# A change to a kernel

A Trainium2 kernel in raw Bass. Each change is traced through the code before it is run; then its result is given, and at the end why.

## The inputs

From the reference program:

~~~python
kernel_name = 'mk_rec_standalone_d1_rec_r8_16dac0'
~~~

The reference program's inputs, by name, type and shape:

~~~text
r_keys: float32 [512, 1024, 64]
r_queries: float32 [512, 64]
L0_rec_W_att: float32 [64, 64]
L0_rec_gru_Wx: float32 [64, 192]
L0_rec_gru_Wh: float32 [64, 192]
L0_rec_gru_b_in: float32 [192]
L0_rec_gru_b_rec: float32 [192]
L0_rec_agru_Wx: float32 [64, 128]
L0_rec_agru_Wh: float32 [64, 128]
L0_rec_agru_b: float32 [128]
~~~

## The kernel

This version passes the check below. Parts that the changes do not touch are left out, as marked.

~~~python
from contextlib import ExitStack
import concourse.bass as bass
from concourse import mybir
F32 = mybir.dt.float32
BF16 = mybir.dt.bfloat16
ALU = mybir.AluOpType
ACT = mybir.ActivationFunctionType
AX_X = mybir.AxisListType.X
P = 128
CHUNK = 4
BODY = 2 * CHUNK
def recurrent_attention_kernel(nc, keys_t, queries_t, weight_columns, bias_columns, agru_b_row, out):
    n_chunks, _, chunk_cols = keys_t.shape
    U = weight_columns.shape[0]
    COLS = chunk_cols // CHUNK
    T = n_chunks * CHUNK
    GC = COLS // 2
    GROUPS = (0, 1)
    HALVES = P // U
    TM = T // P
    BM = HALVES * COLS // P
    assert HALVES == 2 and GC == P and T % BODY == 0
    BODIES = T // BODY
    ROW0 = BODY
    PAIRS, ONES = 32 // BODY, 16 // BODY
    outs_dram = nc.dram_tensor("gru_outputs", (BODIES, 2, P, CHUNK, COLS), F32).ap()
    logits_dram = nc.dram_tensor("logits", (T + ROW0, HALVES, COLS), F32).ap()
    attn_dram = nc.dram_tensor("attention", (HALVES, T, COLS), F32).ap()
# ... lines 29 to 31 left out
    with ExitStack() as ctx:
        def sb(name, shape, dtype=F32):
            return ctx.enter_context(nc.sbuf_tensor(name, shape, dtype))
        def bank(name):
            return ctx.enter_context(nc.psum_tensor(name, [P, 512], F32))
        def sem(name):
            return ctx.enter_context(nc.semaphore(name))
        def sems(name):
            return [sem(f"{name}_{'ab'[g]}") for g in GROUPS]
        weights = sb("weights", [P, 11, U])
        GX_Z, GX_R, GX_H, GH_Z, GH_R, GH_H, AX_R, AX_C, AH_R, AH_C, ATT = range(11)
        BIASES = 6
        B_R, B_Z, B_RH, B_XH, B_AR, B_AC = range(BIASES)
# ... lines 45 to 56 left out
        r_gate = sb("r_gate", [P, 2, GC])
        z_gate = sb("z_gate", [P, 2, GC])
        z_rest = sb("z_rest", [P, 2, GC])
        gated = sb("gated", [P, 2, GC])
        kept = sb("kept", [P, 2, GC])
# ... lines 62 to 67 left out
        attn_rest = sb("attn_rest", [P, 2, COLS])
        a_new = sb("a_new", [P, 2, COLS])
        a_kept = sb("a_kept", [P, 2, COLS])
        state = sb("state", [P, 2, COLS])
        r_bank = [bank(f"r_bank_{'ab'[g]}") for g in GROUPS]
        z_bank = [bank(f"z_bank_{'ab'[g]}") for g in GROUPS]
        c_bank = [bank(f"c_bank_{'ab'[g]}") for g in GROUPS]
# ... lines 75 to 80 left out
        x_loaded = [sem("x_loaded_0"), sem("x_loaded_1")]
        x_used = sem("x_used")
        h_ready, r_summed, rh_summed, z_summed = sems("h_ready"), sems("r_summed"), sems("rh_summed"), sems("z_summed")
        x_summed = sems("x_summed")
        r_ready, z_ready, zr_ready = sems("r_ready"), sems("z_ready"), sems("z_rest_ready")
        gated_ready, cand_ready, new_ready = sems("gated_ready"), sems("cand_ready"), sems("new_ready")
        kept_ready, prod_ready = sems("kept_ready"), sems("prod_ready")
        outs_stored = [sem("outs_stored_0"), sem("outs_stored_1")]
        logits_summed, logits_copied, logits_stored = sem("logits_summed"), sem("logits_copied"), sem("logits_stored")
# ... lines 90 to 92 left out
        back, back_copied, back_copied_late = sem("back"), sem("back_copied"), sem("back_copied_late")
        attn_stored = [sem("attn_stored_first"), sem("attn_stored_rest")]
        a_loaded = [sem("a_loaded_0"), sem("a_loaded_1")]
        ax_summed, ar_summed, rc_summed = sems("ax_summed"), sems("ar_summed"), sems("rc_summed")
        ar_ready, rest_ready = sems("ar_ready"), sem("rest_ready")
        agated_ready, acand_ready, anew_ready = sems("agated_ready"), sems("acand_ready"), sems("anew_ready")
        s_ready, akept_ready = sems("s_ready"), sems("akept_ready")
        out_stored, table_loaded = sem("out_stored"), sem("table_loaded")
        def gcols(g):
            return slice(g * GC, (g + 1) * GC)
        def lanes(half):
            return slice(half * U, (half + 1) * U)
        def h_at(s):
            s = s % BODY
            return h[:, s // CHUNK, s % CHUNK, :]
        def x_at(s):
            s = s % BODY
            return x[:, s // CHUNK, s % CHUNK, :]
        def attn_at(s):
            return attn[:, s // CHUNK, s % CHUNK, :]
        N_WEIGHT_DMAS = HALVES + 1
        N_TURN = TM * BM
        PER_COPY = 4
        N_COPY = N_TURN // PER_COPY
        assert TM == 2 * PER_COPY and BM == 4
        def turn_bank(n):
            return (r_bank + z_bank)[n % 4]
        block = ctx.enter_context(nc.Block())
        @block.sync
        def _(sp):
            def load_x(dram, k, b):
                for half in range(HALVES):
                    rows = lanes(half)
                    src = (dram[k, b, rows] if isinstance(k, int)
                           else dram[bass.ds(k, 1), b, rows].rearrange("a p s c -> (a p) s c"))
                    sp.dma_start(x[lanes(1 - half), b], src).then_inc(x_loaded[b], 16)
            def store_outs(k, b):
                for g in GROUPS:
                    sp.wait_ge(h_ready[g], k * BODY + (CHUNK * (b + 1) + 1))
                dst = (outs_dram[k, b] if isinstance(k, int)
                       else outs_dram[bass.ds(k, 1), b].rearrange("a p s c -> (a p) s c"))
                sp.dma_start(dst, h[:, b]).then_inc(outs_stored[b], 16)
            def store_logits(k):
                sp.wait_ge(logits_copied, k * BODY + BODY)
                for half in range(HALVES):
                    dst = (logit_bodies[k, half] if isinstance(k, int)
                           else logit_bodies[bass.ds(k, 1), half].rearrange("a i c -> (a i) c"))
                    sp.dma_start(dst, logit_rows[half * U:half * U + BODY, :]).then_inc(logits_stored, 16)
            def load_attn(k, b):
                for half in range(HALVES):
                    src = (attn_bodies[k, b, half].rearrange("(a s) c -> a s c", a=1) if isinstance(k, int)
                           else attn_bodies[bass.ds(k, 1), b, half])
                    sp.dma_start(attn[lanes(half), b],
                                 src.broadcast_to((U, CHUNK, COLS))).then_inc(a_loaded[b], 16)
# ... lines 147 to 162 left out
            with sp.Fori(0, BODIES - 1) as k:
# ... lines 164 to 167 left out
                store_logits(k)
            sp.wait_ge(x_loaded[0], 32 * BODIES)
            sp.sem_inc(x_loaded[0], 32)
            def load_rows(m0, m1, part):
                for half in range(HALVES):
                    sp.dma_start(time_rows[:, m0:m1, half * COLS:(half + 1) * COLS],
                                 logits_dram[ROW0 + m0 * P:ROW0 + m1 * P, half].rearrange("(m p) c -> p m c", p=P)
                                 ).then_inc(rows_loaded[part], 16)
            EARLY = (ROW0 + (TM - 1) * P) // BODY
            sp.wait_ge(logits_stored, 32 * (EARLY + 1))
# ... lines 178 to 181 left out
            store_logits(BODIES)
            sp.wait_ge(logits_stored, 32 * (BODIES + 2))
            load_rows(TM - 1, TM, 1)
            for b in range(2):
                sp.wait_ge(outs_stored[b], 16 * (BODIES + 1))
            sp.wait_ge(x_used, T)
            sp.wait_ge(x_summed[0], T + 1)
            for b in range(2):
                load_x(outs_dram, 0, b)
            for half in range(HALVES):
                sp.wait_ge(back_copied, (half + 1) * BM // HALVES)
                sp.wait_ge(back_copied_late, (half + 1) * BM // HALVES)
                for m0, m1, part in ((0, 1, 0), (1, TM, 1)):
                    sp.dma_start(attn_dram[half, m0 * P:m1 * P].rearrange("(m p) c -> p m c", p=P),
                                 time_rows[:, m0:m1, half * COLS:(half + 1) * COLS]).then_inc(attn_stored[part], 16)
            sp.wait_ge(attn_stored[0], 16 * HALVES)
            for b in range(2):
                load_attn(0, b)
            sp.wait_ge(attn_stored[1], 16 * HALVES)
            with sp.Fori(0, BODIES - 1) as k:
                for b in range(2):
                    sp.wait_ge(x_used, k * BODY + (T + CHUNK * (b + 1)))
                    load_x(outs_dram, k + 1, b)
                    for g in GROUPS:
                        sp.wait_ge(anew_ready[g], k * BODY + (CHUNK * (b + 1) + 1))
                    sp.wait_ge(rest_ready, k * BODY + (CHUNK * (b + 1) + 1))
                    load_attn(k + 1, b)
            sp.wait_ge(x_loaded[0], 32 * (2 * BODIES + 1))
            sp.sem_inc(x_loaded[0], 32)
            for g in GROUPS:
                sp.wait_ge(s_ready[g], T + 1)
            sp.dma_start(out, state[:, (T - 1) % 2, :]).then_inc(out_stored, 16)
            sp.wait_ge(out_stored, 16)
        @block.gpsimd
        def _(pool):
            nc.gpsimd.memset(ident[:], 0.0).then_inc(id_zeroed, 1)
            pool.wait_ge(id_zeroed, 1)
            nc.gpsimd.affine_select(out=ident[:], in_=ident[:], compare_op=ALU.not_equal, fill=1.0, base=0,
                                    pattern=[[-1, P]], channel_multiplier=1).then_inc(id_ready, 1)
            for g in GROUPS:
                pool.sem_inc(kept_ready[g], 1)
                pool.sem_inc(prod_ready[g], 1)
                nc.gpsimd.memset(a_kept[:, 1, gcols(g)], 0.0).then_inc(akept_ready[g], 1)
            pool.wait_ge(qw_ready, 1)
            def product(s, g):
                nc.gpsimd.tensor_tensor(prod[:, (s - 1) % BODY, gcols(g)], h_at(s - 1)[:, gcols(g)], qw[:, gcols(g)],
                                        ALU.mult).then_inc(prod_ready[g], 1)
            with pool.Fori(0, T, BODY) as t0:
                for s in range(BODY):
                    due = t0 + (s + 2)
                    if s % 4 == 0:
                        summed = t0 + (s + 5)
                    for g in GROUPS:
                        pool.wait_ge(z_ready[g], due)
                        nc.gpsimd.tensor_tensor(kept[:, g], z_gate[:, g], h_at(s - 1)[:, gcols(g)],
                                                ALU.mult).then_inc(kept_ready[g], 1)
                        if g == 0 and s % 4 == 0:
                            pool.wait_ge(logits_summed, summed)
                        product(s, g)
            for g in GROUPS:
                pool.wait_ge(h_ready[g], T + 1)
                product(BODY, g)
            with pool.Fori(0, T, BODY) as t0:
                soon = t0 + 1
                for s in range(BODY):
                    due, soon = soon, t0 + (s + 2)
                    for g in GROUPS:
                        pool.wait_ge(anew_ready[g], due)
                        nc.gpsimd.tensor_tensor(state[:, (s - 1) % 2, gcols(g)], a_new[:, (s - 1) % 2, gcols(g)],
                                                a_kept[:, (s - 1) % 2, gcols(g)], ALU.add).then_inc(s_ready[g], 1)
                        pool.wait_ge(s_ready[g], due)
                        if g == 0:
                            pool.wait_ge(rest_ready, soon)
                        nc.gpsimd.tensor_tensor(a_kept[:, s % 2, gcols(g)], attn_rest[:, s % 2, gcols(g)],
                                                state[:, (s - 1) % 2, gcols(g)], ALU.mult).then_inc(akept_ready[g], 1)
            for g in GROUPS:
                pool.wait_ge(anew_ready[g], T + 1)
                pool.wait_ge(akept_ready[g], T + 1)
                nc.gpsimd.tensor_tensor(state[:, (T - 1) % 2, gcols(g)], a_new[:, (T - 1) % 2, gcols(g)],
                                        a_kept[:, (T - 1) % 2, gcols(g)], ALU.add).then_inc(s_ready[g], 1)
        @block.scalar
        def _(act):
            for g in GROUPS:
                for q in (r_ready[g], z_ready[g], zr_ready[g], ar_ready[g]):
                    act.sem_inc(q, 1)
            act.sem_inc(rest_ready, 1)
            act.wait_ge(consts_ready, 3)
            nc.scalar.activation(r_gate[:, 0, 0:1], prod[:, BODY - 2, 0:1], ACT.Sigmoid).then_inc(table_loaded, 1)
            act.wait_ge(table_loaded, 1)
            def copy_logits(t0):
                act.wait_ge(logits_summed, t0 + (BODY + 2))
                act.wait_ge(logits_stored, t0 * PAIRS + 32)
                nc.scalar.activation(logit_rows[:], logit_bank[:, 0:COLS], ACT.Copy).then_inc(logits_copied, BODY)
            with act.Fori(0, T, BODY) as t0:
                for s in range(BODY):
                    if s == 2:
                        copy_logits(t0)
                    due = t0 + (s + 2)
                    for g in GROUPS:
                        act.wait_ge(r_summed[g], due)
                        nc.scalar.activation(r_gate[:, g], r_bank[g][:, 0:GC], ACT.Sigmoid).then_inc(r_ready[g], 1)
                        act.wait_ge(z_summed[g], due)
                        nc.scalar.activation(z_gate[:, g], z_bank[g][:, 0:GC], ACT.Sigmoid).then_inc(z_ready[g], 1)
                        nc.scalar.activation(z_rest[:, g], z_bank[g][:, 0:GC], ACT.Sigmoid,
                                             scale=-1.0).then_inc(zr_ready[g], 1)
            copy_logits(T)
            for m in range(BM):
                act.wait_ge(stat_ready, m + 1)
                nc.scalar.activation(batch_rows[:, m], batch_rows[:, m], ACT.Exp, bias=softmax_stat[:, 1, m:m + 1],
                                     accum_out=softmax_stat[:, 2, m:m + 1]).then_inc(exp_ready, 1)
            nc.scalar.activation(r_gate[:, 0, 0:1], prod[:, BODY - 2, 0:1], ACT.Sigmoid).then_inc(table_loaded, 1)
            act.wait_ge(table_loaded, 2)
            for m in range(BM):
                act.wait_ge(back, 2 * m + 2)
                nc.scalar.activation(time_rows[:, PER_COPY:, m * P:(m + 1) * P],
                                     turn_bank(2 * m + 1)[:].rearrange("p (k c) -> p k c", k=PER_COPY),
                                     ACT.Copy).then_inc(back_copied_late, 1)
            with act.Fori(0, T, BODY) as t0:
                pairs = t0 * PAIRS + 32
                for s in range(BODY):
                    due = t0 + (s + 2)
                    if s % CHUNK == 0:
                        act.wait_ge(a_loaded[s // CHUNK], pairs)
                    nc.scalar.activation(attn_rest[:, s % 2], attn_at(s), ACT.Copy, bias=1.0,
                                         scale=-1.0).then_inc(rest_ready, 1)
                    for g in GROUPS:
                        act.wait_ge(ar_summed[g], due)
                        nc.scalar.activation(r_gate[:, g], r_bank[g][:, 0:GC], ACT.Sigmoid).then_inc(ar_ready[g], 1)
        @block.vector
        def _(dve):
            nc.vector.memset(bias_w[:], 0.0).then_inc(split_done, 1)
            nc.vector.memset(ones[:], 1.0).then_inc(consts_ready, 1)
# ... lines 314 to 320 left out
            nc.vector.tensor_copy(bias_sum[:, B_RH], bias_raw[:, 5])
            nc.vector.tensor_copy(bias_sum[:, B_XH], bias_raw[:, 2]).then_inc(split_done, 1)
            dve.wait_ge(split_done, 2)
            nc.vector.tensor_copy(bias_part[:, 0], bias_sum[:]).then_inc(split_done, 1)
# ... lines 325 to 332 left out
            dve.wait_ge(qw_summed, 1)
            nc.vector.tensor_copy(qw[:], logit_bank[:, 0:COLS]).then_inc(qw_ready, 1)
            for g in GROUPS:
                for q in (gated_ready[g], cand_ready[g], new_ready[g], agated_ready[g], acand_ready[g]):
                    dve.sem_inc(q, 1)
                nc.vector.memset(h_at(-1)[:, gcols(g)], 0.0).then_inc(h_ready[g], 1)
                nc.vector.memset(a_new[:, 1, gcols(g)], 0.0).then_inc(anew_ready[g], 1)
            def vec_parts(g):
                return vec_bank[:, g * GC:(g + 1) * GC], vec_bank[:, (2 + g) * GC:(3 + g) * GC]
            def gru_gated(due, s, g):
                dve.wait_ge(r_ready[g], due)
                dve.wait_ge(rh_summed[g], due)
                nc.vector.tensor_tensor(gated[:, g], c_bank[g][:, 0:GC], r_gate[:, g], ALU.mult).then_inc(gated_ready[g], 1)
            def gru_cand(due, s, g):
                cand, new = vec_parts(g)
                dve.wait_ge(gated_ready[g], due)
                nc.vector.tensor_tensor(cand, c_bank[g][:, GC:2 * GC], gated[:, g], ALU.add).then_inc(cand_ready[g], 1)
            def gru_new(due, s, g):
                cand, new = vec_parts(g)
                dve.wait_ge(cand_ready[g], due)
                dve.wait_ge(zr_ready[g], due)
                nc.vector.scalar_tensor_tensor(new, cand, 0.0, z_rest[:, g], ALU.max, ALU.mult).then_inc(new_ready[g], 1)
            def gru_h(due, stored, s, g):
                cand, new = vec_parts(g)
                dve.wait_ge(new_ready[g], due)
                dve.wait_ge(kept_ready[g], due)
                if g == 0 and s % CHUNK == 0:
                    dve.wait_ge(outs_stored[s // CHUNK], stored)
                nc.vector.tensor_tensor(h_at(s)[:, gcols(g)], new, kept[:, g], ALU.add).then_inc(h_ready[g], 1)
            with dve.Fori(0, T, BODY) as t0:
                stored = t0 * ONES + 16
                for s in range(BODY):
                    due = t0 + (s + 2)
                    for g in GROUPS:
                        gru_gated(due, s, g)
                    for g in GROUPS:
                        gru_cand(due, s, g)
                    for g in GROUPS:
                        gru_new(due, s, g)
                    for g in GROUPS:
                        gru_h(due, stored, s, g)
            for n in range(N_COPY):
                part, m = n // BM, n % BM
# ... lines 376 to 378 left out
                if part == 1:
# ... lines 380 to 382 left out
                    nc.vector.tensor_scalar(softmax_stat[:, 1, m:m + 1], softmax_stat[:, 0, m:m + 1], -1.0, None,
                                            ALU.mult).then_inc(stat_ready, 1)
            for m in range(BM):
                dve.wait_ge(exp_ready, m + 1)
                nc.vector.reciprocal(softmax_stat[:, 3, m:m + 1], softmax_stat[:, 2, m:m + 1]).then_inc(stat_ready, 1)
                dve.wait_ge(stat_ready, BM + m + 1)
                nc.vector.tensor_scalar(batch_rows[:, m], batch_rows[:, m], softmax_stat[:, 3, m:m + 1], None,
                                        ALU.mult).then_inc(probs_ready, 1)
            for m in range(BM):
                dve.wait_ge(back, 2 * m + 1)
# ... lines 393 to 395 left out
            def agru_gated(due, s, g):
                dve.wait_ge(ar_ready[g], due)
                dve.wait_ge(rc_summed[g], due)
                nc.vector.tensor_tensor(gated[:, g], c_bank[g][:, 0:GC], r_gate[:, g],
                                        ALU.mult).then_inc(agated_ready[g], 1)
            def agru_cand(due, s, g):
                cand, _ = vec_parts(g)
                dve.wait_ge(agated_ready[g], due)
                nc.vector.tensor_tensor(cand, z_bank[g][:, 0:GC], gated[:, g], ALU.add).then_inc(acand_ready[g], 1)
            def agru_new(due, pairs, s, g):
                cand, _ = vec_parts(g)
                dve.wait_ge(acand_ready[g], due)
                if g == 0 and s % CHUNK == 0:
                    dve.wait_ge(a_loaded[s // CHUNK], pairs)
                nc.vector.scalar_tensor_tensor(a_new[:, s % 2, gcols(g)], cand, 0.0, attn_at(s)[:, gcols(g)],
                                               ALU.max, ALU.mult).then_inc(anew_ready[g], 1)
            with dve.Fori(0, T, BODY) as t0:
                pairs = t0 * PAIRS + 32
                for s in range(BODY):
                    due = t0 + (s + 2)
                    for g in GROUPS:
                        agru_gated(due, s, g)
                    for g in GROUPS:
                        agru_cand(due, s, g)
                    for g in GROUPS:
                        agru_new(due, pairs, s, g)
        @block.tensor
        def _(pe):
            def own(dst, w, moving, start, stop):
                for half in range(HALVES):
                    last = nc.tensor.matmul(dst[lanes(half)], weights[lanes(half), w], moving[lanes(half)],
                                            start=start, stop=stop, skip_group_check=True)
                return last
            def from_x(dst, w, moving):
                for half in range(HALVES):
                    last = nc.tensor.matmul(dst[lanes(half)], weights[lanes(1 - half), w], moving[lanes(1 - half)],
                                            start=True, stop=False, skip_group_check=True)
                return last
            def add_bias(dst, part, stop=False):
                for half in range(HALVES):
                    last = nc.tensor.matmul(dst[lanes(half)], bias_w[lanes(1 - half), part], ones[lanes(1 - half)],
                                            start=False, stop=stop, skip_group_check=True)
                return last
            def alone():
                pe.wait_ge(consts_ready, 3)
            counts = [pe.alloc_register(f"pe_count_{i}") for i in range(4)]
            def count(i, base, more):
                pe.reg_add(counts[i], base, more)
                return counts[i]
            pe.wait_ge(w_loaded, 16 * N_WEIGHT_DMAS)
            own(logit_bank[:, 0:COLS], ATT, q_t[:], True, True).then_inc(qw_summed, 1)
            for g in GROUPS:
                for q in (r_summed[g], rh_summed[g], z_summed[g], ar_summed[g], rc_summed[g]):
                    pe.sem_inc(q, 1)
            pe.wait_ge(qw_ready, 1)
            pe.sem_inc(logits_summed, BODY)
            pe.wait_ge(consts_ready, 3)
            pe.wait_ge(bias_loaded, 16 * 3 * HALVES)
            def gru_x_r(g, s):
                from_x(r_bank[g][:, 0:GC], GX_R, x_at(s)[:, gcols(g)])
                add_bias(r_bank[g][:, 0:GC], B_R)
            def gru_x_z(g, s):
                from_x(z_bank[g][:, 0:GC], GX_Z, x_at(s)[:, gcols(g)])
                add_bias(z_bank[g][:, 0:GC], B_Z)
            def gru_x_h(g, s):
                last = from_x(c_bank[g][:, GC:2 * GC], GX_H, x_at(s)[:, gcols(g)])
                add_bias(c_bank[g][:, GC:2 * GC], B_XH)
                add_bias(c_bank[g][:, 0:GC], B_RH).then_inc(x_summed[g], 1)
                return last
            def logit(i, g, last):
                for half in range(HALVES):
                    mm = nc.tensor.matmul(logit_bank[lanes(half), gcols(g)],
                                          row_sum[lanes(half), BODY - 1 - i:BODY - 1 - i + U],
                                          prod[lanes(half), i, gcols(g)],
                                          start=(i == 0 and g == 0), stop=last, skip_group_check=True)
                return mm
            pe.wait_ge(x_loaded[0], 32)
            gru_x_r(0, 0)
            gru_x_z(0, 0)
            gru_x_h(0, 0)
            with pe.Fori(0, T, BODY) as t0:
                soon, full = count(0, t0, 1), count(2, t0, BODY)
                for s in range(BODY):
                    due, soon = soon, count((s + 1) % 2, t0, s + 2)
                    for g in GROUPS:
                        hs = h_at(s - 1)[:, gcols(g)]
                        o, n, due_o = 1 - g, s + g, (due, soon)[g]
                        alone()
                        pe.wait_ge(h_ready[g], due)
                        pe.wait_ge(x_summed[g], due)
                        own(r_bank[g][:, 0:GC], GH_R, hs, False, True).then_inc(r_summed[g], 1)
                        next_chunk = g == 1 and n % CHUNK == 0
                        if next_chunk:
                            loads = count(3, t0 * PAIRS, (n // BODY + 1) * 32)
                        alone()
                        if next_chunk:
                            pe.wait_ge(x_loaded[n // CHUNK % 2], loads)
                        pe.wait_ge(r_ready[o], due_o)
                        gru_x_r(o, n)
                        own(c_bank[g][:, 0:GC], GH_H, hs, False, True).then_inc(rh_summed[g], 1)
                        alone()
                        pe.wait_ge(zr_ready[o], due_o)
                        gru_x_z(o, n)
                        own(z_bank[g][:, 0:GC], GH_Z, hs, False, True).then_inc(z_summed[g], 1)
                        alone()
                        pe.wait_ge(cand_ready[o], due_o)
                        last = gru_x_h(o, n)
                        if g == 0 and s % CHUNK == CHUNK - 1:
                            last.then_inc(x_used, CHUNK)
                        alone()
                        pe.wait_ge(prod_ready[g], due)
# ... lines 507 to 515 left out
                    mm = logit(i, g, i == BODY - 1)
                mm.then_inc(logits_summed, 1)
            pe.wait_ge(id_ready, 1)
            pe.wait_ge(x_summed[0], T + 1)
            for g in GROUPS:
                pe.wait_ge(zr_ready[g], T + 1)
            for n in range(N_COPY):
                part, m = n // BM, n % BM
                if m == 0:
                    pe.wait_ge(rows_loaded[part], 16 * HALVES)
                if n >= 4:
                    pe.wait_ge(turned_copied, n - 3)
                for k in range(PER_COPY):
                    last = nc.tensor.transpose(turn_bank(n)[:, k * P:(k + 1) * P],
                                               time_rows[:, part * PER_COPY + k, m * P:(m + 1) * P], ident[:])
                last.then_inc(turned, 1)
            for n in range(N_COPY):
                m, part = n // 2, n % 2
                pe.wait_ge(probs_ready, m + 1)
                if n >= 4:
                    pe.wait_ge((back_copied, back_copied_late)[part], m - 1)
                for k in range(PER_COPY):
                    last = nc.tensor.transpose(turn_bank(n)[:, k * P:(k + 1) * P],
                                               batch_rows[:, m, (part * PER_COPY + k) * P:(part * PER_COPY + k + 1) * P],
                                               ident[:])
                last.then_inc(back, 1)
            pe.wait_ge(back_copied, BM)
            pe.wait_ge(back_copied_late, BM)
            def agru_x_r(g, s):
                from_x(r_bank[g][:, 0:GC], AX_R, x_at(s)[:, gcols(g)])
                add_bias(r_bank[g][:, 0:GC], B_AR).then_inc(ax_summed[g], 1)
            def agru_x_c(g, s):
                last = from_x(z_bank[g][:, 0:GC], AX_C, x_at(s)[:, gcols(g)])
                add_bias(z_bank[g][:, 0:GC], B_AC, True).then_inc(ax_summed[g], 1)
                return last
            def from_kept(g, s):
                return a_kept[:, (s - 1) % 2, gcols(g)]
            pe.wait_ge(x_loaded[0], 32 * (BODIES + 2))
            agru_x_r(0, 0)
            agru_x_c(0, 0)
            pe.wait_ge(akept_ready[0], 1)
            own(c_bank[0][:, 0:GC], AH_C, from_kept(0, 0), True, False)
            pe.wait_ge(ax_summed[0], 2)
            own(r_bank[0][:, 0:GC], AH_R, from_kept(0, 0), False, False)
            with pe.Fori(0, T, BODY) as t0:
                soon = count(0, t0, 1)
                for s in range(BODY):
                    due, soon = soon, count((s + 1) % 2, t0, s + 2)
                    for g in GROUPS:
                        ns = a_new[:, (s - 1) % 2, gcols(g)]
                        o, n, due_o = 1 - g, s + g, (due, soon)[g]
                        twice = count(2, t0 * 2, 2 * (n + 1))
                        alone()
                        pe.wait_ge(anew_ready[g], due)
                        own(r_bank[g][:, 0:GC], AH_R, ns, False, True).then_inc(ar_summed[g], 1)
                        next_chunk = g == 1 and n % CHUNK == 0
                        if next_chunk:
                            loads = count(3, t0 * PAIRS, 32 * (BODIES + 1 + 2 * (n // BODY)))
                        alone()
                        if next_chunk:
                            pe.wait_ge(x_loaded[n // CHUNK % 2], loads)
                        pe.wait_ge(ar_ready[o], due_o)
                        agru_x_r(o, n)
                        own(c_bank[g][:, 0:GC], AH_C, ns, False, True).then_inc(rc_summed[g], 1)
                        alone()
                        pe.wait_ge(acand_ready[o], due_o)
                        last = agru_x_c(o, n)
                        if g == 0 and s % CHUNK == CHUNK - 1:
                            last.then_inc(x_used, CHUNK)
                        alone()
                        pe.wait_ge(akept_ready[o], due_o)
                        own(c_bank[o][:, 0:GC], AH_C, from_kept(o, n), True, False)
                        alone()
                        pe.wait_ge(ax_summed[o], twice)
                        own(r_bank[o][:, 0:GC], AH_R, from_kept(o, n), False, False)
def kernel(r_keys, r_queries, L0_rec_W_att, L0_rec_gru_Wx, L0_rec_gru_Wh, L0_rec_gru_b_in, L0_rec_gru_b_rec,
           L0_rec_agru_Wx, L0_rec_agru_Wh, L0_rec_agru_b):
    import numpy as np
    import concourse.bacc as bacc
    from concourse.bass_utils import run_bass_kernel_spmd
    B, T, E = r_keys.shape
    half = B // 2
    keys = np.asarray(r_keys).reshape(2, half, T // CHUNK, CHUNK, E)
    arrays = {
        "keys_t": keys.transpose(2, 0, 4, 3, 1).reshape(T // CHUNK, 2 * E, CHUNK * half),
        "queries_t": np.asarray(r_queries).reshape(2, half, -1).transpose(0, 2, 1).reshape(-1, half),
        "weight_columns": np.concatenate([np.asarray(w) for w in (
            L0_rec_gru_Wx, L0_rec_gru_Wh, L0_rec_agru_Wx, L0_rec_agru_Wh, np.asarray(L0_rec_W_att).T)], axis=1),
        "bias_columns": np.concatenate([np.asarray(b).reshape(-1, E) for b in (
            L0_rec_gru_b_in, L0_rec_gru_b_rec, L0_rec_agru_b)]).T,
        "agru_b_row": np.tile(np.asarray(L0_rec_agru_b).reshape(1, 2, 1, E), (1, 1, 2, 1)).reshape(1, 2, 2 * E),
    }
    arrays = {k: np.ascontiguousarray(v) for k, v in arrays.items()}
    nc = bacc.Bacc("TRN2", target_bir_lowering=False, num_devices=1)
    args = [nc.dram_tensor(f"in_{k}", v.shape, F32, kind="ExternalInput").ap() for k, v in arrays.items()]
    out = nc.dram_tensor("out_state", (2 * E, half), F32, kind="ExternalOutput").ap()
    recurrent_attention_kernel(nc, *args, out)
    r = run_bass_kernel_spmd(nc, [{f"in_{k}": v for k, v in arrays.items()}], core_ids=[0])
    state = r.results[0]["out_state"]
    return np.ascontiguousarray(state.reshape(2, E, half).transpose(0, 2, 1).reshape(B, E))
~~~

## The check

Each version is built for the chip and then run in the instruction-level simulator with its race detector on. The run must end, and the outputs must be finite and agree with the reference within bounds. A version can fail by a data race, a semaphore race, a deadlock, NaN or inf, wrong values, a read of memory that it has not written, or a refusal by the build. The simulator fills memory that was never written with NaN and refuses most reads of bytes that still belong to an earlier tile.

## Change 1, to the kernel above

~~~diff
--- before.py
+++ after.py
@@ -38,6 +38,9 @@
             return ctx.enter_context(nc.semaphore(name))
         def sems(name):
             return [sem(f"{name}_{'ab'[g]}") for g in GROUPS]
+        PARTS = ((0, slice(0, GC // 2)), (1, slice(GC // 2, GC)))
+        def part_sems(name):
+            return [[sem(f"{name}_{'ab'[g]}{part}") for part, _ in PARTS] for g in GROUPS]
         weights = sb("weights", [P, 11, U])
         GX_Z, GX_R, GX_H, GH_Z, GH_R, GH_H, AX_R, AX_C, AH_R, AH_C, ATT = range(11)
         BIASES = 6
@@ -81,9 +84,10 @@
         x_loaded = [sem("x_loaded_0"), sem("x_loaded_1")]
         x_used = sem("x_used")
         h_ready, r_summed, rh_summed, z_summed = sems("h_ready"), sems("r_summed"), sems("rh_summed"), sems("z_summed")
-        x_summed = sems("x_summed")
+        xr_summed, xz_summed, brh_summed, xh_summed = (
+            sems(name) for name in ("xr_summed", "xz_summed", "brh_summed", "xh_summed"))
         r_ready, z_ready, zr_ready = sems("r_ready"), sems("z_ready"), sems("z_rest_ready")
-        gated_ready, cand_ready, new_ready = sems("gated_ready"), sems("cand_ready"), sems("new_ready")
+        gated_ready, cand_ready, new_ready = part_sems("gated_ready"), part_sems("cand_ready"), part_sems("new_ready")
         kept_ready, prod_ready = sems("kept_ready"), sems("prod_ready")
         outs_stored = [sem("outs_stored_0"), sem("outs_stored_1")]
         logits_summed, logits_copied, logits_stored = sem("logits_summed"), sem("logits_copied"), sem("logits_stored")
@@ -93,13 +97,18 @@
         back, back_copied, back_copied_late = sem("back"), sem("back_copied"), sem("back_copied_late")
         attn_stored = [sem("attn_stored_first"), sem("attn_stored_rest")]
         a_loaded = [sem("a_loaded_0"), sem("a_loaded_1")]
-        ax_summed, ar_summed, rc_summed = sems("ax_summed"), sems("ar_summed"), sems("rc_summed")
+        axr_summed, axc_summed, ar_summed, rc_summed = (
+            sems(name) for name in ("axr_summed", "axc_summed", "ar_summed", "rc_summed"))
         ar_ready, rest_ready = sems("ar_ready"), sem("rest_ready")
-        agated_ready, acand_ready, anew_ready = sems("agated_ready"), sems("acand_ready"), sems("anew_ready")
+        agated_ready, acand_ready, anew_ready = part_sems("agated_ready"), part_sems("acand_ready"), sems("anew_ready")
         s_ready, akept_ready = sems("s_ready"), sems("akept_ready")
         out_stored, table_loaded = sem("out_stored"), sem("table_loaded")
         def gcols(g):
             return slice(g * GC, (g + 1) * GC)
+        def hid_part(g):
+            return c_bank[g][:, 0:GC]
+        def inp_part(g):
+            return c_bank[g][:, GC:2 * GC]
         def lanes(half):
             return slice(half * U, (half + 1) * U)
         def h_at(s):
@@ -185,7 +194,7 @@
             for b in range(2):
                 sp.wait_ge(outs_stored[b], 16 * (BODIES + 1))
             sp.wait_ge(x_used, T)
-            sp.wait_ge(x_summed[0], T + 1)
+            sp.wait_ge(xh_summed[0], T + 2)
             for b in range(2):
                 load_x(outs_dram, 0, b)
             for half in range(HALVES):
@@ -206,8 +215,9 @@
                         sp.wait_ge(anew_ready[g], k * BODY + (CHUNK * (b + 1) + 1))
                     sp.wait_ge(rest_ready, k * BODY + (CHUNK * (b + 1) + 1))
                     load_attn(k + 1, b)
-            sp.wait_ge(x_loaded[0], 32 * (2 * BODIES + 1))
-            sp.sem_inc(x_loaded[0], 32)
+            for loaded, count in ((x_loaded[0], 2 * BODIES + 1), (a_loaded[0], BODIES)):
+                sp.wait_ge(loaded, 32 * count)
+                sp.sem_inc(loaded, 32)
             for g in GROUPS:
                 sp.wait_ge(s_ready[g], T + 1)
             sp.dma_start(out, state[:, (T - 1) % 2, :]).then_inc(out_stored, 16)
@@ -296,17 +306,22 @@
                 nc.scalar.activation(time_rows[:, PER_COPY:, m * P:(m + 1) * P],
                                      turn_bank(2 * m + 1)[:].rearrange("p (k c) -> p k c", k=PER_COPY),
                                      ACT.Copy).then_inc(back_copied_late, 1)
+            def rest(s):
+                nc.scalar.activation(attn_rest[:, s % 2], attn_at(s % BODY), ACT.Copy, bias=1.0,
+                                     scale=-1.0).then_inc(rest_ready, 1)
+            act.wait_ge(a_loaded[0], 32)
+            rest(0)
             with act.Fori(0, T, BODY) as t0:
-                pairs = t0 * PAIRS + 32
-                for s in range(BODY):
-                    due = t0 + (s + 2)
-                    if s % CHUNK == 0:
-                        act.wait_ge(a_loaded[s // CHUNK], pairs)
-                    nc.scalar.activation(attn_rest[:, s % 2], attn_at(s), ACT.Copy, bias=1.0,
-                                         scale=-1.0).then_inc(rest_ready, 1)
+                for s in range(BODY):
+                    done, due = t0 + (s + 1), t0 + (s + 2)
                     for g in GROUPS:
                         act.wait_ge(ar_summed[g], due)
                         nc.scalar.activation(r_gate[:, g], r_bank[g][:, 0:GC], ACT.Sigmoid).then_inc(ar_ready[g], 1)
+                        if g == 0:
+                            act.wait_ge(akept_ready[1], done)
+                            if (s + 1) % CHUNK == 0:
+                                act.wait_ge(a_loaded[(s + 1) // CHUNK % 2], t0 * PAIRS + 32 * (1 + (s + 1) // BODY))
+                            rest(s + 1)
         @block.vector
         def _(dve):
             nc.vector.memset(bias_w[:], 0.0).then_inc(split_done, 1)
@@ -333,7 +348,7 @@
             dve.wait_ge(qw_summed, 1)
             nc.vector.tensor_copy(qw[:], logit_bank[:, 0:COLS]).then_inc(qw_ready, 1)
             for g in GROUPS:
-                for q in (gated_ready[g], cand_ready[g], new_ready[g], agated_ready[g], acand_ready[g]):
+                for q in (*gated_ready[g], *cand_ready[g], *new_ready[g], *agated_ready[g], *acand_ready[g]):
                     dve.sem_inc(q, 1)
                 nc.vector.memset(h_at(-1)[:, gcols(g)], 0.0).then_inc(h_ready[g], 1)
                 nc.vector.memset(a_new[:, 1, gcols(g)], 0.0).then_inc(anew_ready[g], 1)
@@ -342,34 +357,43 @@
             def gru_gated(due, s, g):
                 dve.wait_ge(r_ready[g], due)
                 dve.wait_ge(rh_summed[g], due)
-                nc.vector.tensor_tensor(gated[:, g], c_bank[g][:, 0:GC], r_gate[:, g], ALU.mult).then_inc(gated_ready[g], 1)
+                for part, c in PARTS:
+                    nc.vector.tensor_tensor(gated[:, g, c], hid_part(g)[:, c], r_gate[:, g, c],
+                                            ALU.mult).then_inc(gated_ready[g][part], 1)
             def gru_cand(due, s, g):
-                cand, new = vec_parts(g)
-                dve.wait_ge(gated_ready[g], due)
-                nc.vector.tensor_tensor(cand, c_bank[g][:, GC:2 * GC], gated[:, g], ALU.add).then_inc(cand_ready[g], 1)
+                cand, _ = vec_parts(g)
+                for part, c in PARTS:
+                    dve.wait_ge(gated_ready[g][part], due)
+                    if part == 0:
+                        dve.wait_ge(xh_summed[g], due)
+                    nc.vector.tensor_tensor(cand[:, c], inp_part(g)[:, c], gated[:, g, c],
+                                            ALU.add).then_inc(cand_ready[g][part], 1)
             def gru_new(due, s, g):
                 cand, new = vec_parts(g)
-                dve.wait_ge(cand_ready[g], due)
-                dve.wait_ge(zr_ready[g], due)
-                nc.vector.scalar_tensor_tensor(new, cand, 0.0, z_rest[:, g], ALU.max, ALU.mult).then_inc(new_ready[g], 1)
+                for part, c in PARTS:
+                    dve.wait_ge(cand_ready[g][part], due)
+                    if part == 0:
+                        dve.wait_ge(zr_ready[g], due)
+                    nc.vector.scalar_tensor_tensor(new[:, c], cand[:, c], 0.0, z_rest[:, g, c],
+                                                   ALU.max, ALU.mult).then_inc(new_ready[g][part], 1)
             def gru_h(due, stored, s, g):
-                cand, new = vec_parts(g)
-                dve.wait_ge(new_ready[g], due)
-                dve.wait_ge(kept_ready[g], due)
-                if g == 0 and s % CHUNK == 0:
-                    dve.wait_ge(outs_stored[s // CHUNK], stored)
-                nc.vector.tensor_tensor(h_at(s)[:, gcols(g)], new, kept[:, g], ALU.add).then_inc(h_ready[g], 1)
+                _, new = vec_parts(g)
+                for part, c in PARTS:
+                    dve.wait_ge(new_ready[g][part], due)
+                    if part == 0:
+                        dve.wait_ge(kept_ready[g], due)
+                        if g == 0 and s % CHUNK == 0:
+                            dve.wait_ge(outs_stored[s // CHUNK], stored)
+                    last = nc.vector.tensor_tensor(h_at(s)[:, gcols(g)][:, c], new[:, c], kept[:, g, c], ALU.add)
+                last.then_inc(h_ready[g], 1)
             with dve.Fori(0, T, BODY) as t0:
                 stored = t0 * ONES + 16
                 for s in range(BODY):
                     due = t0 + (s + 2)
                     for g in GROUPS:
                         gru_gated(due, s, g)
-                    for g in GROUPS:
                         gru_cand(due, s, g)
-                    for g in GROUPS:
                         gru_new(due, s, g)
-                    for g in GROUPS:
                         gru_h(due, stored, s, g)
             for n in range(N_COPY):
                 part, m = n // BM, n % BM
@@ -396,28 +420,33 @@
             def agru_gated(due, s, g):
                 dve.wait_ge(ar_ready[g], due)
                 dve.wait_ge(rc_summed[g], due)
-                nc.vector.tensor_tensor(gated[:, g], c_bank[g][:, 0:GC], r_gate[:, g],
-                                        ALU.mult).then_inc(agated_ready[g], 1)
+                for part, c in PARTS:
+                    nc.vector.tensor_tensor(gated[:, g, c], c_bank[g][:, c], r_gate[:, g, c],
+                                            ALU.mult).then_inc(agated_ready[g][part], 1)
             def agru_cand(due, s, g):
                 cand, _ = vec_parts(g)
-                dve.wait_ge(agated_ready[g], due)
-                nc.vector.tensor_tensor(cand, z_bank[g][:, 0:GC], gated[:, g], ALU.add).then_inc(acand_ready[g], 1)
+                for part, c in PARTS:
+                    dve.wait_ge(agated_ready[g][part], due)
+                    if part == 0:
+                        dve.wait_ge(axc_summed[g], due)
+                    nc.vector.tensor_tensor(cand[:, c], z_bank[g][:, c], gated[:, g, c],
+                                            ALU.add).then_inc(acand_ready[g][part], 1)
             def agru_new(due, pairs, s, g):
                 cand, _ = vec_parts(g)
-                dve.wait_ge(acand_ready[g], due)
-                if g == 0 and s % CHUNK == 0:
-                    dve.wait_ge(a_loaded[s // CHUNK], pairs)
-                nc.vector.scalar_tensor_tensor(a_new[:, s % 2, gcols(g)], cand, 0.0, attn_at(s)[:, gcols(g)],
-                                               ALU.max, ALU.mult).then_inc(anew_ready[g], 1)
+                for part, c in PARTS:
+                    dve.wait_ge(acand_ready[g][part], due)
+                    if part == 0 and g == 0 and s % CHUNK == 0:
+                        dve.wait_ge(a_loaded[s // CHUNK], pairs)
+                    last = nc.vector.scalar_tensor_tensor(a_new[:, s % 2, gcols(g)][:, c], cand[:, c], 0.0,
+                                                          attn_at(s)[:, gcols(g)][:, c], ALU.max, ALU.mult)
+                last.then_inc(anew_ready[g], 1)
             with dve.Fori(0, T, BODY) as t0:
                 pairs = t0 * PAIRS + 32
                 for s in range(BODY):
                     due = t0 + (s + 2)
                     for g in GROUPS:
                         agru_gated(due, s, g)
-                    for g in GROUPS:
                         agru_cand(due, s, g)
-                    for g in GROUPS:
                         agru_new(due, pairs, s, g)
         @block.tensor
         def _(pe):
@@ -426,15 +455,15 @@
                     last = nc.tensor.matmul(dst[lanes(half)], weights[lanes(half), w], moving[lanes(half)],
                                             start=start, stop=stop, skip_group_check=True)
                 return last
-            def from_x(dst, w, moving):
+            def from_x(dst, w, moving, start):
                 for half in range(HALVES):
                     last = nc.tensor.matmul(dst[lanes(half)], weights[lanes(1 - half), w], moving[lanes(1 - half)],
-                                            start=True, stop=False, skip_group_check=True)
+                                            start=start, stop=False, skip_group_check=True)
                 return last
-            def add_bias(dst, part, stop=False):
+            def add_bias(dst, part, start=False, stop=False):
                 for half in range(HALVES):
                     last = nc.tensor.matmul(dst[lanes(half)], bias_w[lanes(1 - half), part], ones[lanes(1 - half)],
-                                            start=False, stop=stop, skip_group_check=True)
+                                            start=start, stop=stop, skip_group_check=True)
                 return last
             def alone():
                 pe.wait_ge(consts_ready, 3)
@@ -445,22 +474,22 @@
             pe.wait_ge(w_loaded, 16 * N_WEIGHT_DMAS)
             own(logit_bank[:, 0:COLS], ATT, q_t[:], True, True).then_inc(qw_summed, 1)
             for g in GROUPS:
-                for q in (r_summed[g], rh_summed[g], z_summed[g], ar_summed[g], rc_summed[g]):
+                for q in (r_summed[g], rh_summed[g], z_summed[g], xh_summed[g], ar_summed[g], rc_summed[g], axc_summed[g]):
                     pe.sem_inc(q, 1)
             pe.wait_ge(qw_ready, 1)
             pe.sem_inc(logits_summed, BODY)
             pe.wait_ge(consts_ready, 3)
             pe.wait_ge(bias_loaded, 16 * 3 * HALVES)
             def gru_x_r(g, s):
-                from_x(r_bank[g][:, 0:GC], GX_R, x_at(s)[:, gcols(g)])
-                add_bias(r_bank[g][:, 0:GC], B_R)
+                from_x(r_bank[g][:, 0:GC], GX_R, x_at(s)[:, gcols(g)], True)
+                add_bias(r_bank[g][:, 0:GC], B_R).then_inc(xr_summed[g], 1)
             def gru_x_z(g, s):
-                from_x(z_bank[g][:, 0:GC], GX_Z, x_at(s)[:, gcols(g)])
-                add_bias(z_bank[g][:, 0:GC], B_Z)
+                from_x(z_bank[g][:, 0:GC], GX_Z, x_at(s)[:, gcols(g)], True)
+                add_bias(z_bank[g][:, 0:GC], B_Z).then_inc(xz_summed[g], 1)
             def gru_x_h(g, s):
-                last = from_x(c_bank[g][:, GC:2 * GC], GX_H, x_at(s)[:, gcols(g)])
-                add_bias(c_bank[g][:, GC:2 * GC], B_XH)
-                add_bias(c_bank[g][:, 0:GC], B_RH).then_inc(x_summed[g], 1)
+                add_bias(hid_part(g), B_RH, start=True).then_inc(brh_summed[g], 1)
+                last = from_x(inp_part(g), GX_H, x_at(s)[:, gcols(g)], False)
+                add_bias(inp_part(g), B_XH, stop=True).then_inc(xh_summed[g], 1)
                 return last
             def logit(i, g, last):
                 for half in range(HALVES):
@@ -482,7 +511,7 @@
                         o, n, due_o = 1 - g, s + g, (due, soon)[g]
                         alone()
                         pe.wait_ge(h_ready[g], due)
-                        pe.wait_ge(x_summed[g], due)
+                        pe.wait_ge(xr_summed[g], due)
                         own(r_bank[g][:, 0:GC], GH_R, hs, False, True).then_inc(r_summed[g], 1)
                         next_chunk = g == 1 and n % CHUNK == 0
                         if next_chunk:
@@ -492,13 +521,17 @@
                             pe.wait_ge(x_loaded[n // CHUNK % 2], loads)
                         pe.wait_ge(r_ready[o], due_o)
                         gru_x_r(o, n)
-                        own(c_bank[g][:, 0:GC], GH_H, hs, False, True).then_inc(rh_summed[g], 1)
+                        alone()
+                        pe.wait_ge(xz_summed[g], due)
+                        own(z_bank[g][:, 0:GC], GH_Z, hs, False, True).then_inc(z_summed[g], 1)
                         alone()
                         pe.wait_ge(zr_ready[o], due_o)
                         gru_x_z(o, n)
-                        own(z_bank[g][:, 0:GC], GH_Z, hs, False, True).then_inc(z_summed[g], 1)
-                        alone()
-                        pe.wait_ge(cand_ready[o], due_o)
+                        alone()
+                        pe.wait_ge(brh_summed[g], due)
+                        own(hid_part(g), GH_H, hs, False, True).then_inc(rh_summed[g], 1)
+                        alone()
+                        pe.wait_ge(cand_ready[o][1], due_o)
                         last = gru_x_h(o, n)
                         if g == 0 and s % CHUNK == CHUNK - 1:
                             last.then_inc(x_used, CHUNK)
@@ -516,7 +549,7 @@
                     mm = logit(i, g, i == BODY - 1)
                 mm.then_inc(logits_summed, 1)
             pe.wait_ge(id_ready, 1)
-            pe.wait_ge(x_summed[0], T + 1)
+            pe.wait_ge(xh_summed[0], T + 2)
             for g in GROUPS:
                 pe.wait_ge(zr_ready[g], T + 1)
             for n in range(N_COPY):
@@ -542,11 +575,11 @@
             pe.wait_ge(back_copied, BM)
             pe.wait_ge(back_copied_late, BM)
             def agru_x_r(g, s):
-                from_x(r_bank[g][:, 0:GC], AX_R, x_at(s)[:, gcols(g)])
-                add_bias(r_bank[g][:, 0:GC], B_AR).then_inc(ax_summed[g], 1)
+                from_x(r_bank[g][:, 0:GC], AX_R, x_at(s)[:, gcols(g)], True)
+                add_bias(r_bank[g][:, 0:GC], B_AR).then_inc(axr_summed[g], 1)
             def agru_x_c(g, s):
-                last = from_x(z_bank[g][:, 0:GC], AX_C, x_at(s)[:, gcols(g)])
-                add_bias(z_bank[g][:, 0:GC], B_AC, True).then_inc(ax_summed[g], 1)
+                last = from_x(z_bank[g][:, 0:GC], AX_C, x_at(s)[:, gcols(g)], True)
+                add_bias(z_bank[g][:, 0:GC], B_AC, stop=True).then_inc(axc_summed[g], 1)
                 return last
             def from_kept(g, s):
                 return a_kept[:, (s - 1) % 2, gcols(g)]
@@ -555,7 +588,7 @@
             agru_x_c(0, 0)
             pe.wait_ge(akept_ready[0], 1)
             own(c_bank[0][:, 0:GC], AH_C, from_kept(0, 0), True, False)
-            pe.wait_ge(ax_summed[0], 2)
+            pe.wait_ge(axr_summed[0], 1)
             own(r_bank[0][:, 0:GC], AH_R, from_kept(0, 0), False, False)
             with pe.Fori(0, T, BODY) as t0:
                 soon = count(0, t0, 1)
@@ -564,7 +597,6 @@
                     for g in GROUPS:
                         ns = a_new[:, (s - 1) % 2, gcols(g)]
                         o, n, due_o = 1 - g, s + g, (due, soon)[g]
-                        twice = count(2, t0 * 2, 2 * (n + 1))
                         alone()
                         pe.wait_ge(anew_ready[g], due)
                         own(r_bank[g][:, 0:GC], AH_R, ns, False, True).then_inc(ar_summed[g], 1)
@@ -578,7 +610,7 @@
                         agru_x_r(o, n)
                         own(c_bank[g][:, 0:GC], AH_C, ns, False, True).then_inc(rc_summed[g], 1)
                         alone()
-                        pe.wait_ge(acand_ready[o], due_o)
+                        pe.wait_ge(acand_ready[o][1], due_o)
                         last = agru_x_c(o, n)
                         if g == 0 and s % CHUNK == CHUNK - 1:
                             last.then_inc(x_used, CHUNK)
@@ -586,7 +618,7 @@
                         pe.wait_ge(akept_ready[o], due_o)
                         own(c_bank[o][:, 0:GC], AH_C, from_kept(o, n), True, False)
                         alone()
-                        pe.wait_ge(ax_summed[o], twice)
+                        pe.wait_ge(axr_summed[o], due_o)
                         own(r_bank[o][:, 0:GC], AH_R, from_kept(o, n), False, False)
 def kernel(r_keys, r_queries, L0_rec_W_att, L0_rec_gru_Wx, L0_rec_gru_Wh, L0_rec_gru_b_in, L0_rec_gru_b_rec,
            L0_rec_agru_Wx, L0_rec_agru_Wh, L0_rec_agru_b):
~~~

### Trace

1. The hunks in the diff's order:
- `PARTS` splits a group's 128 columns into 0:64 and 64:128; `part_sems` makes four semaphores per name.
- `x_summed` becomes `xr_summed, xz_summed, brh_summed, xh_summed`; gated, cand and new semaphores become per part; `ax_summed` becomes `axr_summed, axc_summed`; agated and acand become per part; `hid_part` and `inp_part` name the halves of `c_bank[g]`.
- SP waits `xh_summed[0]` for T+2, and adds 32 to `a_loaded[0]` at the end.
- ACT: `rest(0)` before the AGRU loop, `rest(s + 1)` inside it after the group 0 sigmoid.
- DVE: seeds per part, halved instructions, one group's whole chain before the other's.
- PE: `from_x` and `add_bias` take `start`; `gru_x_h` starts with the hidden bias; GH_Z moves ahead of GH_H; AGRU waits use `axr_summed`.

2. Names and seeds. `xh_summed` and `axc_summed` are seeded 1 by `pe.sem_inc`; `xr_summed`, `xz_summed`, `brh_summed` and `axr_summed` are not. All DVE part semaphores are seeded by `dve.sem_inc`. About 18 semaphores are added to a list of under a hundred, below the 256 on the core, of which some are reserved. No printed line still uses `x_summed` or `ax_summed`; the left-out lines cannot be checked for them.

3. GRU counts on PE. `gru_x_*(0,0)` runs before the loop, then iteration (s,0) does (1,s) and (s,1) does (0,s+1). Before `own(r_bank[g])` at step s, `xr_summed[g]` is s+1 and `due` is t0+s+1, equal. At s=0: 1 against 1 for group 0; group 1 gets its 1 in iteration (0,0). `xz_summed` and `brh_summed` follow the same count. DVE waits `xh_summed[g]` for s+2: the seed plus s+1 calls of `gru_x_h`, equal. At the end group 0 has 1 + (T+1) = T+2, which is what SP and PE wait for. The constant change from T+1 to T+2 is the seed.

4. Written bits in `c_bank`. Does `from_x(inp_part(g), ..., False)` add to the previous step's value? `add_bias(hid_part(g), B_RH, start=True)` runs first, over both halves (partitions 0:64 and 64:128). The Trainium skill's PSUM page says a first matmul clears bits over the whole 2 KiB bank on the quadrants it writes. So columns 128:256 are clear, the x matmul overwrites them, `B_XH` adds, and GH_H later adds to the bias in 0:128. No second start falls in the bank between. All four quadrants are covered.

5. Does that start hit a bank the DVE still reads? PE waits `cand_ready[o][1]` for `due_o`. In iteration (s,0), o=1, the value s+1 means cand of step s-1; in (s,1), o=0, s+2 means cand of step s. Cand part 1 waits for gated part 1 and follows cand part 0, itself behind gated part 0, so every read of `c_bank[o]` has ended. In the other direction, gated waits `rh_summed[g]`, whose GH_H matmul comes after `gru_x_h(g,s)` on PE; matmuls complete in program order, per the Trainium skill's TensorE page. No matmul to `c_bank[g]` is then in flight while gated or cand reads it.

6. z path. `own(z_bank[g], GH_Z)` now precedes GH_H. `gru_x_z(g,s)` is an iteration earlier, and ACT's two reads of `z_bank[g]` end with `zr_ready`, awaited before the next `gru_x_z`. Pool's `kept` reads `h_at(s - 1)` under `z_ready`, which follows a z matmul issued after the `h_ready` wait; still ordered.

7. DVE halves. `gated[:, g, c]`, `cand[:, c]`, `new[:, c]` each have their own semaphore wait between writer and reader, so the stale same-engine read is covered. `gru_h` and `agru_new` increment only on part 1. Can part 0 be unfinished when `h_ready` rises? VectorE is strict FIFO on the skill's TensorE page, and the DRAIN in its Vector page keeps a next operation that is held from starting before the pipe empties; part 1 completing follows part 0. Operands: each instruction has one PSUM input (`hid_part`, `inp_part`, `cand`, `new`) and one from SBUF, legal for VectorE, fp32 output.

8. Reuse of the buffers under the new order. `r_gate` and `z_rest` of step s+1 are written after `r_summed` and `z_summed`, which follow `h_ready[g]` of step s, hence after the DVE reads. `kept[:, g]` likewise. The `vec_bank` halves are rewritten after their reads too: DVE's wait for `r_ready[g]` at step s+1 follows `h_ready[g]` of step s.

9. Deadlock in the GRU loop. DVE at (s, group 0) needs `rh_summed[0]` from PE (s,0). Before that PE waits for `r_ready[1]` and `zr_ready[1]` at s+1, step s-1 values, whose matmuls were in (s-1,1). `gru_x_h(1,s)` waits cand(1,s-1), whose inputs are all earlier. PE (s,1) waits `h_ready[1]` of step s-1, already before DVE group 0 of step s, then `r_ready[0]`, `zr_ready[0]` and cand(0,s), all fed by (s,0). DVE group 0's h needs Pool's kept for group 0 and, at s = 0 and 4, `outs_stored` of the previous body from SP. The logit matmuls (lines 507 to 515) are left out; their pacing through `prod_ready` is unchanged. No cycle.

10. AGRU counts. `axr_summed[o]` after `agru_x_r(o,n)` is n+1; `due_o` is s+1 for (o=1,n=s) and s+2 for (o=0,n=s+1): equal. The preloop wait of 1 fits. `axc_summed[g]` is seed plus s+1 = s+2, equal to DVE's `due`. PE rewrites `z_bank[o]` only after `acand_ready[o][1]`, and `c_bank[o]` after the same wait, which also covers the gated reads.

11. ACT's `rest`. Slots are (s+1)%2. The last reader of that slot is Pool's a_kept multiply of step s-1, whose group 1 instruction brings `akept_ready[1]` to s+1 (memset 1, then step j makes j+2). The new wait is `done` = t0+s+1: exact; group 0 precedes it on each Pool core. At s=0 it is 1, from the memset. `rest_ready` is 1 + 1 after `rest(0)`, which meets Pool's first `soon` = 2; after `rest(s+1)` it is s+3, what step s+1 needs.

12. `a_loaded` values. At s=3: `a_loaded[1]` for t0*4+32; at s=7: `a_loaded[0]` for t0*4+64, the next body. On the last trip that is 32*(BODIES+1). Loads give 32*BODIES, and SP adds 32 after waiting for 32*BODIES, so the last wait is met and no earlier wait can be satisfied by it. `rest(T)` reads chunk 0 of the last body, still loaded.

13. Does reading ahead clash with `load_attn(k + 1, b)`? SP waits `rest_ready` for k*8+4(b+1)+1, reached by rest(4b+3), plus both `anew_ready`. All reads of chunk b are done. Cycle check: ACT at s=7 waits for a load needing steps up to 3 only; at s=3 it waits for a load issued after the previous body's step 7. ACT's Pool wait needs rest(s-1), already issued. No cycle.

14. Phase change. PE's transposes into `r_bank` and `z_bank` wait `zr_ready` T+1, behind the r sigmoid on ACT's queue. `load_x(outs_dram, 0, b)` follows `xh_summed[0]` T+2, after the extra x reads of n=T. These close.

15. Forecast. No fault was found. The riskiest new access is `add_bias(hid_part(g), B_RH, start=True)`, clearing a bank that DVE reads; `pe.wait_ge(cand_ready[o][1], due_o)` closes it. Next is `rest(s + 1)`, closed by `act.wait_ge(akept_ready[1], done)`. The forecast is a pass; what doubt remains lies in the left-out lines.

Verdict before the run: it passes the check (chance of passing: 87 in 100).

### Result

The version failed with a data race.

~~~text
PsumBankConflict: PSUM bank conflict (core 0): PE WRITE(c_bank_a) and the earlier PE WRITE(c_bank_a) both use PSUM bank 4, partitions 0-31, and nothing orders them: the earlier instruction is PE instruction #15 and engine PE is only synchronized with PE instructions through #12. PSUM collision: two Tensor Engine matmuls from different row tiles (stationary operands at SBUF partitions 64 and 0, tiling mode 64x64) write the same PSUM bank quadrant (partitions 0-63 and 0-63) without ordering. The PE array runs different row tiles of one tiling mode concurrently; on trn2 this is NRT error 1004 (PSUM_COLLISION) at 4 or more fp32 columns per matmul and silently wrong sums at 1-2 columns.
Prior Instruction I-1389 :  PE Matmult out=[dt.float32@c_bank_a_set+128:[[512, 64], [1, 128]]] in=[dt.bfloat16@ones_set+8192:[[128, 64], [1, 128]], dt.bfloat16@bias_w_set+24768:[[384, 64], [1, 64]]] start_tensor_calc=False stop_tensor_calc=True tile_size=(64, 64) tile_position=(64, 0) 
Current Instruction I-1422 :  PE Matmult wait:S[brh_summed_a]>=R[PE_pe_count_0] out=[dt.float32@c_bank_a_set:[[512, 64], [1, 128]]] in=[dt.float32@h_set+1792:[[2048, 64], [1, 128]], dt.float32@weights_set+320:[[704, 64], [1, 64]]] start_tensor_calc=False stop_tensor_calc=True tile_size=(64, 64) tile_position=(0, 0) 
~~~

## Trying a fix

I-1389, the earlier write and PE instruction #15, is the `B_XH` bias matmul into `c_bank_a` columns from 128, on row tile 64. I-1422 is `GH_H` into columns from 0, on row tile 0. Both use bank 4, partitions 0-63. The wait `brh_summed_a` orders PE only through #12. The change made `gru_x_h` increment `brh_summed` after `B_RH`, then issue `GX_H` and `B_XH` into the same bank; `pe.wait_ge(brh_summed[g], due)` set off the fault. Disjoint columns do not help. A repair can await the last of these matmuls, marked by `xh_summed[g]`: seed 1 plus s+1 calls gives t0+s+2, which is `soon`, not `due`. Moving `B_RH` last would lose its bank-clearing start. `GH_R`, `GH_Z` and the attention waits already follow their banks' last bias matmul.

~~~diff
--- before.py
+++ after.py
@@ -85,6 +85,6 @@
         x_used = sem("x_used")
         h_ready, r_summed, rh_summed, z_summed = sems("h_ready"), sems("r_summed"), sems("rh_summed"), sems("z_summed")
-        xr_summed, xz_summed, brh_summed, xh_summed = (
-            sems(name) for name in ("xr_summed", "xz_summed", "brh_summed", "xh_summed"))
+        xr_summed, xz_summed, xh_summed = (
+            sems(name) for name in ("xr_summed", "xz_summed", "xh_summed"))
         r_ready, z_ready, zr_ready = sems("r_ready"), sems("z_ready"), sems("z_rest_ready")
         gated_ready, cand_ready, new_ready = part_sems("gated_ready"), part_sems("cand_ready"), part_sems("new_ready")
@@ -488,5 +488,5 @@
                 add_bias(z_bank[g][:, 0:GC], B_Z).then_inc(xz_summed[g], 1)
             def gru_x_h(g, s):
-                add_bias(hid_part(g), B_RH, start=True).then_inc(brh_summed[g], 1)
+                add_bias(hid_part(g), B_RH, start=True)
                 last = from_x(inp_part(g), GX_H, x_at(s)[:, gcols(g)], False)
                 add_bias(inp_part(g), B_XH, stop=True).then_inc(xh_summed[g], 1)
@@ -529,5 +529,5 @@
                         gru_x_z(o, n)
                         alone()
-                        pe.wait_ge(brh_summed[g], due)
+                        pe.wait_ge(xh_summed[g], soon)
                         own(hid_part(g), GH_H, hs, False, True).then_inc(rh_summed[g], 1)
                         alone()
~~~

`GH_H` now starts only after `B_XH` of its own step, and so after every opposite-row-tile write to that bank. The count matches for both groups: `gru_x_h(g, s)` precedes the wait on PE, so no deadlock arises, and the next increment of `xh_summed[g]` comes after the wait. Using `due` would be one short because of the seed. The remaining risk is a second fault in the halved DVE chains, the early `rest` or the left-out logit lines. Chance of passing: 86 in 100.

The patched version passed the check.

The run confirms that waiting for `xh_summed[g]` at `soon` orders the bank; the patched version was not run on a chip. It cures the fault, giving up only the separate `brh_summed` signal. One reading in the try is false: "Moving `B_RH` last would lose its bank-clearing start". The start could move to `from_x(inp_part(g), ...)`, whose two matmuls, one for each half of the partitions, would clear the same bits. No other printed place needs mending.

## Why change 1 failed

Different row tiles of one tiling mode may not write one PSUM bank and quadrant at once, and software must order them: the message says so, and so does the Trainium skill's PSUM page. Before the change, `x_summed` rose on the last x sum, and its wait before GH_R covered GH_H too.

On a chip, overlap would be an error. Twelve matmuls lie between `gru_x_h(0, 0)` and this GH_H, and whether they always prevent overlap is not run.

The trace in hindsight. No step tested one PE matmul against another in a different row tile. Step 5 treated `c_bank` only as PE against DVE, and leaned on matmuls completing in program order; that does not forbid overlapping writes. Step 3 checked `brh_summed` for its value, not for which matmuls it covers, and step 4 went through the same bank for written bits only. Step 15 left the remaining doubt to the left-out lines, but the fault stood in printed ones.

The code showed the two row tiles: `add_bias` and `from_x` take `lanes(1 - half)`, `own` takes `lanes(half)`, both into `dst[lanes(half)]`.

Step 7 also used the DRAIN as completion evidence, though the Vector page says it is not a data-visibility fence. The patched version leaves those lines alone and passes.

To carry over. When one PE semaphore is split into several, check for each later matmul that some wait or explicit drain before it covers every earlier matmul of the same tiling mode from another row tile into the same PSUM bank and quadrant, other columns included.
